# A change to a kernel

A Trainium2 kernel in Tile for eight cores. Each change is traced through the code before it is run; then its result is given, and at the end why.

## The inputs

From the reference program:

~~~python
kernel_name = 'mk_prb_d1_jaxref_r8_114a4e'
~~~

The reference program's inputs, by name, type and shape, before any split over the cores:

~~~text
L0_attn_x: bfloat16 [4, 512, 256]
L0_attn_wq: bfloat16 [256, 2048]
L0_attn_w_down: bfloat16 [256, 128]
L0_attn_w_up: bfloat16 [128, 4096]
L0_attn_wo: bfloat16 [2048, 256]
L0_ffn_gate_w: bfloat16 [8, 256]
L0_ffn_w1: bfloat16 [8, 256, 176]
L0_ffn_w2: bfloat16 [8, 176, 256]
L0_ffn_w3: bfloat16 [8, 256, 176]
L0_ffn_sw1: bfloat16 [256, 176]
L0_ffn_sw2: bfloat16 [176, 256]
L0_ffn_sw3: bfloat16 [256, 176]
~~~

## The kernel

This version passes the check below.

~~~python
import numpy as np
import ml_dtypes
import concourse.bass as bass
import concourse.tile as tile
from concourse import mybir
from concourse.masks import make_identity
from concourse.kernels.custom_comms.operand import get_peer_info
from concourse.libnrt import ArmIdentity
BF = mybir.dt.bfloat16
F32 = mybir.dt.float32
U32 = mybir.dt.uint32
ACTF = mybir.ActivationFunctionType
ALU = mybir.AluOpType
ET = mybir.EngineType
def input_shard_spec():
    return {
        "L0_attn_x": (("core_a", "core_b"), None, None),
        "L0_attn_wq": (None, "hbm"),
        "L0_attn_w_up": (None, "hbm"),
        "L0_attn_wo": ("hbm", None),
        "L0_ffn_w1": ("hbm", None, None),
        "L0_ffn_w3": ("hbm", None, None),
        "L0_ffn_w2": ("hbm", None, None),
        "L0_ffn_sw1": (None, "hbm"),
        "L0_ffn_sw3": (None, "hbm"),
        "L0_ffn_sw2": ("hbm", None),
    }
def rope_tables():
    inv = 1.0 / 10000.0 ** (np.arange(0, 128, 2, dtype=np.float32) / np.float32(128))
    ang = np.arange(512, dtype=np.float32)[:, None] * inv[None, :].astype(np.float32)
    cos = np.cos(ang).T
    sin = np.sin(ang).T
    cos = np.concatenate([cos, cos], 0).astype(ml_dtypes.bfloat16)
    sin = np.concatenate([sin, sin], 0).astype(ml_dtypes.bfloat16)
    return np.ascontiguousarray(np.stack([cos, sin, -sin], 1))
def kernel(tc, ins, outs):
    nc = tc.nc
    x = ins["L0_attn_x"]
    out = outs[0]
    pid = nc.vector.partition_id()
    cs_dram = nc.inline_tensor(rope_tables(), name="rope_cs")
    from contextlib import ExitStack
    with ExitStack() as st:
        cpool = st.enter_context(tc.sbuf_pool(name="const", bufs=1))
        wpool = st.enter_context(tc.sbuf_pool(name="weights", bufs=1))
        apool = st.enter_context(tc.sbuf_pool(name="acts", bufs=1))
        rpool = st.enter_context(tc.sbuf_pool(name="rope", bufs=2))
        ppool = st.enter_context(tc.sbuf_pool(name="probs", bufs=2))
        opool = st.enter_context(tc.sbuf_pool(name="onorm", bufs=3))
        psp = st.enter_context(tc.psum_pool(name="ps", bufs=8))
        def smt():
            return psp.tile([128, 512], F32, name="bank")
        x_sb = apool.tile([128, 4, 256], BF, name="x_sb")
        xv = x.rearrange("b (i p) d -> p (b i) d", p=128)
        nc.sync.dma_start(x_sb[:, 0:2, :], xv[:, 0:2, :])
        nc.scalar.dma_start(x_sb[:, 2:4, :], xv[:, 2:4, :])
        wd = wpool.tile([128, 2, 128], BF, name="wd")
        nc.sync.dma_start(wd[:], ins["L0_attn_w_down"].rearrange("(p k) c -> p k c", k=2))
        gw_sb = wpool.tile([8, 256], BF, name="gw_sb")
        nc.sync.dma_start(gw_sb[:], ins["L0_ffn_gate_w"][:, :])
        wup = wpool.tile([128, 8, 2, 128], BF, name="wup")
        nc.sync.dma_start(wup[:].rearrange("p h s c -> p (h s c)"), ins["L0_attn_w_up"][:, :])
        wq = wpool.tile([128, 2, 1024], BF, name="wq")
        nc.sync.dma_start(wq[:], ins["L0_attn_wq"].rearrange("(p k) c -> p k c", k=2))
        cs = wpool.tile([128, 3, 512], BF, name="cs")
        nc.sync.dma_start(cs[:], cs_dram[:, :, :])
        w1 = wpool.tile([128, 4, 2, 176], BF, name="w1")
        w3 = wpool.tile([128, 4, 2, 176], BF, name="w3")
        sw1 = wpool.tile([128, 2, 88], BF, name="sw1")
        sw3 = wpool.tile([128, 2, 88], BF, name="sw3")
        nc.sync.dma_start(w1[:], ins["L0_ffn_w1"].rearrange("e (p k) h -> p e k h", k=2))
        nc.sync.dma_start(w3[:], ins["L0_ffn_w3"].rearrange("e (p k) h -> p e k h", k=2))
        nc.sync.dma_start(sw1[:], ins["L0_ffn_sw1"].rearrange("(p k) h -> p k h", k=2))
        nc.sync.dma_start(sw3[:], ins["L0_ffn_sw3"].rearrange("(p k) h -> p k h", k=2))
        wo = wpool.tile([128, 8, 256], BF, name="wo")
        nc.sync.dma_start(wo[:], ins["L0_attn_wo"].rearrange("(h p) d -> p h d", p=128))
        w2 = wpool.tile([128, 7, 256], BF, name="w2")
        w2f = ins["L0_ffn_w2"].rearrange("e h d -> (e h) d")
        sw2 = ins["L0_ffn_sw2"]
        nc.gpsimd.memset(w2[:, 6, :], 0.0)
        nc.sync.dma_start(w2[:, 0:5, :], w2f[0:640, :].rearrange("(j p) d -> p j d", p=128))
        nc.sync.dma_start(w2[0:64, 5, :], w2f[640:704, :])
        nc.sync.dma_start(w2[64:128, 5, :], sw2[0:64, :])
        nc.sync.dma_start(w2[0:24, 6, :], sw2[64:88, :])
        scr = cpool.tile([128, 2], F32, name="scr")
        nc.vector.memset(scr[:], 1.0)
        nc.scalar.activation(scr[:, 0:1], scr[:, 1:2], ACTF.Sqrt)
        ident = cpool.tile([128, 128], BF, name="ident")
        make_identity(nc, ident[:])
        warm = cpool.tile([128, 512], BF, name="warm")
        nc.gpsimd.memset(warm[:], 0.0)
        wps = smt()
        def warmup(n):
            for _ in range(n):
                nc.tensor.matmul(wps[:], lhsT=warm[:, 0:128], rhs=warm[:], start=True, stop=True)
        warmup(3)
        ones = cpool.tile([128, 128], BF, name="ones")
        nc.vector.memset(ones[:], 1.0)
        iota8 = cpool.tile([128, 8], F32, name="iota8")
        nc.gpsimd.iota(iota8[:], pattern=[[1, 8]], base=0, channel_multiplier=0, allow_small_or_imprecise_dtypes=True)
        iown = cpool.tile([128, 4], F32, name="iown")
        nc.vector.tensor_copy(iown[:], iota8[:, bass.ds((pid % 2) * 4, 4)])
        ckv1 = apool.tile([128, 4, 129], BF, name="ckv1")
        nc.vector.memset(ckv1[:, :, 128:129], 1.0)
        def tr_x(src, dst, eng):
            v = src[:].rearrange("p i (d k) -> p i k d", k=2)
            for h in range(2):
                ps = smt()
                pb = ps[:].bitcast(BF)[:, 0:512].rearrange("p (k t) -> p k t", k=2)
                for i in range(2):
                    for k in range(2):
                        nc.tensor.transpose(pb[:, k, i * 128 : (i + 1) * 128], v[:, 2 * h + i, k, :], ident[:])
                eng[h](dst[:, :, h * 256 : h * 256 + 256], pb)
        xT = apool.tile([128, 2, 512], BF, name="xT")
        tr_x(x_sb, xT, [nc.scalar.copy, nc.scalar.copy])
        warmup(4)
        stats = apool.tile([128, 4, 6], F32, name="stats")
        mv = apool.tile([128, 4, 2], F32, name="mv")
        for i in range(4):
            nc.vector.bn_stats(stats[:, i, :], x_sb[:, i, :])
            nc.vector.bn_aggr(mv[:, i, :], stats[:, i, :])
        vare = apool.tile([128, 4], F32, name="vare")
        nc.vector.tensor_scalar(vare[:], mv[:, :, 1], 1e-5, None, ALU.add)
        sd = apool.tile([128, 4], F32, name="sd")
        nc.scalar.activation(sd[:], vare[:], ACTF.Sqrt)
        rstd = apool.tile([128, 4], F32, name="rstd")
        nc.vector.reciprocal(rstd[:], sd[:])
        xn = apool.tile([128, 4, 256], BF, name="xn")
        for i in range(4):
            nc.vector.tensor_scalar(xn[:, i, :], x_sb[:, i, :], mv[:, i, 0:1], rstd[:, i : i + 1], ALU.subtract, ALU.mult)
        scr2 = cpool.tile([128, 1], F32, name="scr2")
        nc.scalar.activation(scr2[:], sd[:, 0:1], ACTF.Exp, scale=-1.0)
        xnT = apool.tile([128, 2, 512], BF, name="xnT")
        tr_x(xn, xnT, [nc.vector.tensor_copy, nc.vector.tensor_copy])
        gwT = apool.tile([128, 2, 8], BF, name="gwT")
        gps = smt()
        gpb = gps[:].bitcast(BF)[:, 0:16].rearrange("p (k e) -> p k e", k=2)
        gv = gw_sb[:].rearrange("e (d k) -> e k d", k=2)
        for k in range(2):
            nc.tensor.transpose(gpb[:, k, :], gv[:, k, :], ident[0:8, 0:8])
        nc.vector.tensor_copy(gwT[:], gpb)
        lps = smt()
        for k in range(2):
            nc.tensor.matmul(lps[:, 32:40], lhsT=ones[:], rhs=gwT[:, k, :], start=(k == 0), stop=(k == 1))
        for i in range(4):
            for k in range(2):
                nc.tensor.matmul(
                    lps[:, i * 8 : i * 8 + 8], lhsT=xT[:, k, i * 128 : (i + 1) * 128], rhs=gwT[:, k, :], start=(k == 0), stop=(k == 1)
                )
        mG = apool.tile([128, 4, 8], F32, name="mG")
        nc.vector.tensor_tensor(
            mG[:], lps[:, 32:40].unsqueeze(1).to_broadcast([128, 4, 8]), mv[:, :, 0:1].to_broadcast([128, 4, 8]), ALU.mult
        )
        lg = apool.tile([128, 4, 8], F32, name="lg")
        nc.vector.tensor_tensor(lg[:], lps[:, 0:32].rearrange("p (i e) -> p i e", e=8), mG[:], ALU.subtract)
        lg2 = apool.tile([128, 4, 8], F32, name="lg2")
        nc.vector.tensor_tensor(lg2[:], lg[:], rstd[:].unsqueeze(2).to_broadcast([128, 4, 8]), ALU.mult)
        eg = apool.tile([128, 4, 8], F32, name="eg")
        nc.scalar.activation(eg[:], lg2[:], ACTF.Exp, scale=-1.0)
        nc.vector.tensor_scalar(eg[:], eg[:], 1.0, None, ALU.add)
        sg = apool.tile([128, 4, 8], F32, name="sg")
        nc.vector.reciprocal(sg[:], eg[:])
        mx = apool.tile([128, 4, 8], F32, name="mx")
        mi = apool.tile([128, 4, 8], U32, name="mi")
        for i in range(4):
            nc.vector.max(mx[:, i, :], sg[:, i, :])
            nc.vector.max_index(mi[:, i, :], mx[:, i, :], sg[:, i, :])
        mif = apool.tile([128, 4, 2], F32, name="mif")
        nc.vector.tensor_copy(mif[:], mi[:, :, 0:2])
        den = apool.tile([128, 4], F32, name="den")
        nc.vector.scalar_tensor_tensor(den[:], mx[:, :, 0], 1e-20, mx[:, :, 1], ALU.add, ALU.add)
        rden = apool.tile([128, 4], F32, name="rden")
        nc.vector.reciprocal(rden[:], den[:])
        wts = apool.tile([128, 4, 2], F32, name="wts")
        nc.vector.scalar_tensor_tensor(
            wts[:], mx[:, :, 0:2], 1.25, rden[:].unsqueeze(2).to_broadcast([128, 4, 2]), ALU.mult, ALU.mult
        )
        eq = apool.tile([128, 4, 2, 4], F32, name="eq")
        nc.vector.tensor_tensor(
            eq[:], iown[:].unsqueeze(1).unsqueeze(1).to_broadcast([128, 4, 2, 4]), mif[:].unsqueeze(3).to_broadcast([128, 4, 2, 4]), ALU.is_equal
        )
        nc.vector.tensor_tensor(eq[:], eq[:], wts[:].unsqueeze(3).to_broadcast([128, 4, 2, 4]), ALU.mult)
        cown = apool.tile([128, 4, 4], F32, name="cown")
        nc.vector.tensor_tensor(cown[:], eq[:, :, 0, :], eq[:, :, 1, :], ALU.add)
        ckvT = apool.tile([128, 512], BF, name="ckvT")
        ps = smt()
        for k in range(2):
            nc.tensor.matmul(ps[:], lhsT=wd[:, k, :], rhs=xnT[:, k, :], start=(k == 0), stop=(k == 1))
        nc.scalar.copy(ckvT[:], ps[:])
        wk = wpool.tile([128, 4, 2, 2, 64], BF, name="wk")
        for s in range(2):
            nc.gpsimd.tensor_copy(wk[:, :, s], wup[:, :, 0, :].rearrange("p (g a) (c s) -> p g s a c", g=4, s=2)[:, :, s])
        wqv = wq[:].rearrange("p k (g c s) -> p k g s c", g=4, s=2)
        cos_b = cs[:, 0:1, :].to_broadcast([128, 2, 512])
        sin_b = cs[:, 1:3, :]
        rot_all = apool.tile([128, 4, 2, 2, 512], BF, name="rot_all")
        kr_all = rot_all[:, :, 0]
        qr_all = rot_all[:, :, 1]
        def rope(g, w, mm):
            raw = rpool.tile([128, 2, 512], BF, name="raw", bufs=4)
            for h in range(2):
                ps = smt()
                mm(ps, h)
                nc.scalar.copy(raw[:, h, :], ps[:])
            A = rpool.tile([128, 2, 512], BF, name="A", bufs=3)
            B = rpool.tile([128, 2, 512], BF, name="B", bufs=3)
            nc.vector.tensor_tensor(A[:], raw[:], cos_b, ALU.mult)
            (nc.vector if g == 0 else nc.gpsimd).tensor_tensor(B[:], raw[:], sin_b, ALU.mult)
            nc.vector.tensor_tensor(rot_all[:, g, w], A[:], B[:, ::-1, :], ALU.add)
        def proj(g):
            def mmq(ps, h):
                for k in range(2):
                    nc.tensor.matmul(ps[:], lhsT=wqv[:, k, g, h, :], rhs=xnT[:, k, :], start=(k == 0), stop=(k == 1))
            def mmk(ps, h):
                nc.tensor.matmul(ps[:], lhsT=wk[:, g, h].rearrange("p a c -> p (a c)"), rhs=ckvT[:], start=True, stop=True)
            rope(g, 1, mmq)
            rope(g, 0, mmk)
        proj(0)
        ps = smt()
        cb = ps[:].bitcast(BF)[:, 0:512].rearrange("p (i c) -> p i c", c=128)
        for i in range(4):
            nc.tensor.transpose(cb[:, i, :], ckvT[:, i * 128 : (i + 1) * 128], ident[:])
        nc.scalar.copy(ckv1[:, :, 0:128], cb)
        gt = apool.tile([128, 4, 896], BF, name="gt")
        nc.gpsimd.memset(gt[:, :, 792:896], 0.0)
        def moe_up(i, c):
            segs = (0, 1) if c == 0 else (2, 3)
            ts = slice(i * 128, (i + 1) * 128)
            hu = []
            for wt, swt in ((w1, sw1), (w3, sw3)):
                ps = smt()
                hu.append(ps)
                for k in range(2):
                    nc.tensor.matmul(
                        ps[:, 0:352].rearrange("p (e h) -> p e h", e=2),
                        lhsT=xnT[:, k, ts],
                        rhs=wt[:, segs[0] : segs[0] + 2, k, :],
                        start=(k == 0),
                        stop=(k == 1),
                    )
                if c == 1:
                    for k in range(2):
                        nc.tensor.matmul(ps[:, 352:440], lhsT=xnT[:, k, ts], rhs=swt[:, k, :], start=(k == 0), stop=(k == 1))
            hps, ups = hu
            width = 352 if c == 0 else 440
            th = opool.tile([128, 440], F32, name="th", bufs=2)
            nc.scalar.activation(th[:, 0:width], hps[:, 0:width], ACTF.Tanh, scale=0.5)
            sl = opool.tile([128, 440], BF, name="sl")
            nc.vector.scalar_tensor_tensor(sl[:, 0:width], th[:, 0:width], 1.0, hps[:, 0:width], ALU.add, ALU.mult)
            for n, e in enumerate(segs):
                nc.vector.scalar_tensor_tensor(
                    gt[:, i, e * 176 : e * 176 + 176],
                    ups[:, n * 176 : n * 176 + 176],
                    cown[:, i, e : e + 1],
                    sl[:, n * 176 : n * 176 + 176],
                    ALU.mult,
                    ALU.mult,
                )
            if c == 1:
                nc.vector.scalar_tensor_tensor(gt[:, i, 704:792], ups[:, 352:440], 0.5, sl[:, 352:440], ALU.mult, ALU.mult)
        gT = apool.tile([128, 7, 512], BF, name="gT")
        def gtr(m):
            w = 128
            ps = smt()
            pb = ps[:].bitcast(BF)[:, 0:512]
            for i in range(4):
                nc.tensor.transpose(pb[0:w, i * 128 : (i + 1) * 128], gt[:, i, m * 128 : m * 128 + w], ident[:])
            (nc.scalar.copy if m % 2 or m > 3 else nc.vector.tensor_copy)(gT[0:w, m, :], pb[0:w, :])
        wvT = wpool.tile([128, 8, 128], BF, name="wvT")
        wvo = wpool.tile([128, 8, 256], BF, name="wvo")
        def wvo_tr():
            ps = smt()
            pb = ps[:].bitcast(BF).rearrange("p (h l) -> p h l", h=8)
            for h in range(8):
                nc.tensor.transpose(pb[:, h, :], wup[:, h, 1, :], ident[:])
            nc.vector.tensor_copy(wvT[:], pb)
        def wvo_mm(g):
            ps = smt()
            pv = ps[:].rearrange("p (b d) -> p b d", d=256)
            for h in range(2):
                nc.tensor.matmul(pv[:, h, :], lhsT=wvT[:, g * 2 + h, :], rhs=wo[:, g * 2 + h, :], start=True, stop=True)
            nc.scalar.copy(wvo[:, g * 2 : g * 2 + 2, :], pv)
        oT = apool.tile([128, 8, 512], BF, name="oT")
        ri_all = apool.tile([128, 4, 4, 2], F32, name="ri_all")
        SCALE = 128.0 ** -0.5
        pts = [None] * 4
        POFF = [0, 512, 1024, 896]
        def scores(g):
            pt = ppool.tile([128, 2, 1280], BF, name="pt")
            pts[g] = pt
            for js in ((0,), (1, 3), (2,)):
                scs = [smt(), smt()]
                o0 = POFF[js[0]]
                n = 0
                for j in js:
                    w = 512 - 128 * j
                    for s in range(2):
                        for a in range(2):
                            pr = slice(a * 64, a * 64 + 64)
                            nc.tensor.matmul(
                                scs[a][:, n : n + w],
                                lhsT=kr_all[pr, g, s, j * 128 : (j + 1) * 128],
                                rhs=qr_all[pr, g, s, j * 128 : 512],
                                start=(s == 0),
                                stop=(s == 1),
                            )
                    n += w
                for a in range(2):
                    nc.scalar.activation(pt[:, a, o0 : o0 + n], scs[a][:, 0:n], ACTF.Exp, scale=SCALE)
                for j in js:
                    dg = pt[:, :, POFF[j] : POFF[j] + 128]
                    nc.gpsimd.affine_select(dg, dg, pattern=[[0, 2], [1, 128]], compare_op=ALU.is_ge, fill=0.0, base=0, channel_multiplier=-1)
        def attv(g, i):
            pt = pts[g]
            av = smt()
            for a in range(2):
                for j in range(i + 1):
                    c0 = POFF[j] + (i - j) * 128
                    nc.tensor.matmul(
                        av[:, a * 129 : a * 129 + 129],
                        lhsT=pt[:, a, c0 : c0 + 128],
                        rhs=ckv1[:, j, :],
                        start=(j == 0),
                        stop=(j == i),
                    )
            avv = av[:, 0:258].rearrange("p (a c) -> p a c", c=129)
            ri = ri_all[:, g, i, :]
            nc.vector.reciprocal(ri, avv[:, :, 128])
            on = opool.tile([128, 2, 128], BF, name="on")
            nc.vector.tensor_tensor(on[:], avv[:, :, 0:128], ri.unsqueeze(2).to_broadcast([128, 2, 128]), ALU.mult)
            ab = av[:].bitcast(BF)[:, 768:1024].rearrange("p (a t) -> p a t", a=2)
            for a in range(2):
                nc.tensor.transpose(ab[:, a, :], on[:, a, :], ident[:])
            nc.scalar.copy(oT[:, 2 * g : 2 * g + 2, i * 128 : (i + 1) * 128], ab)
        base = apool.tile([128, 4, 256], F32, name="base")
        part = apool.tile([128, 4, 256], BF, name="part")
        pos = [None] * 4
        def out_a(i):
            po = smt()
            pos[i] = po
            ts = slice(i * 128, (i + 1) * 128)
            for m in range(7):
                w = 128
                nc.tensor.matmul(po[:, 0:256], lhsT=gT[0:w, m, ts], rhs=w2[0:w, m, :], start=(m == 0), stop=(m == 6))
        def out_base(i):
            nc.vector.scalar_tensor_tensor(base[:, i, :], x_sb[:, i, :], 0.5, pos[i][:, 0:256], ALU.mult, ALU.add)
        def out_b(i):
            po = smt()
            ts = slice(i * 128, (i + 1) * 128)
            for h in range(8):
                nc.tensor.matmul(po[:, 0:256], lhsT=oT[:, h, ts], rhs=wvo[:, h, :], start=(h == 0), stop=(h == 7))
            nc.vector.tensor_tensor(part[:, i, :], base[:, i, :], po[:, 0:256], ALU.add)
        def safe_attention():
            with tc.For_i(0, 4) as g:
                with tc.For_i(0, 4) as i:
                    ql = opool.tile([128, 2, 128], BF, name="ql")
                    nc.vector.tensor_copy(ql[:], qr_all[:, bass.ds(g, 1), :, bass.ds(i * 128, 128)].rearrange("p o s t -> p (o s) t"))
                    kl = opool.tile([128, 2, 512], BF, name="kl")
                    nc.vector.tensor_copy(kl[:], kr_all[:, bass.ds(g, 1), :, :].rearrange("p o s t -> p (o s) t"))
                    sc = smt()
                    av = smt()
                    for a in range(2):
                        pr = slice(a * 64, a * 64 + 64)
                        for s in range(2):
                            nc.tensor.matmul(
                                sc[:],
                                lhsT=ql[pr, s, :],
                                rhs=kl[pr, s, :],
                                start=(s == 0),
                                stop=(s == 1),
                            )
                        sf = rpool.tile([128, 512], F32, name="sf")
                        nc.vector.tensor_tensor(sf[:], sc[:], negm[:, bass.ds(384 - i * 128, 512)], ALU.add)
                        nm = opool.tile([128, 1], F32, name="nm")
                        nc.vector.reduce_max(nm[:], sf[:], axis=mybir.AxisListType.X)
                        nc.vector.tensor_scalar(nm[:], nm[:], -SCALE, None, ALU.mult)
                        pf = opool.tile([128, 512], BF, name="pf")
                        nc.scalar.activation(pf[:], sf[:], ACTF.Exp, bias=nm[:], scale=SCALE)
                        tb = sc[:].bitcast(BF)
                        for j in range(4):
                            nc.tensor.transpose(tb[:, j * 128 : (j + 1) * 128], pf[:, j * 128 : (j + 1) * 128], ident[:])
                        pT = opool.tile([128, 512], BF, name="pT")
                        nc.vector.tensor_copy(pT[:], tb[:, 0:512])
                        for j in range(4):
                            nc.tensor.matmul(
                                av[:, 0:129], lhsT=pT[:, j * 128 : (j + 1) * 128], rhs=ckv1[:, j, :], start=(j == 0), stop=(j == 3)
                            )
                        rs = opool.tile([128, 1], F32, name="rs")
                        nc.vector.reciprocal(rs[:], av[:, 128:129])
                        o1 = opool.tile([128, 128], BF, name="o1")
                        nc.vector.tensor_scalar(o1[:], av[:, 0:128], rs[:], None, ALU.mult)
                        ob = av[:].bitcast(BF)[:, 768:896]
                        nc.tensor.transpose(ob, o1[:], ident[:])
                        nc.vector.tensor_copy(oT[:, bass.ds(g * 2 + a, 1), bass.ds(i * 128, 128)].rearrange("p o t -> p (o t)"), ob)
        proj(1)
        scores(0)
        moe_up(0, 0)
        proj(2)
        moe_up(0, 1)
        scores(1)
        for i in range(4):
            attv(0, i)
        moe_up(1, 0)
        proj(3)
        moe_up(1, 1)
        scores(2)
        wvo_tr()
        for i in range(4):
            attv(1, i)
        moe_up(2, 0)
        moe_up(2, 1)
        wvo_mm(0)
        wvo_mm(1)
        wvo_mm(2)
        wvo_mm(3)
        scores(3)
        negm = cpool.tile([128, 896], F32, name="negm")
        nc.gpsimd.memset(negm[:], 0.0)
        nc.gpsimd.affine_select(negm[:], negm[:], pattern=[[-1, 896]], compare_op=ALU.is_ge, fill=-1e37, base=384, channel_multiplier=1)
        moe_up(3, 0)
        for i in range(4):
            attv(2, i)
        moe_up(3, 1)
        gtr(0)
        gtr(1)
        for i in range(4):
            attv(3, i)
        gtr(2)
        gtr(3)
        gtr(4)
        gtr(5)
        gtr(6)
        rif = ri_all[:].rearrange("p a b c -> p (a b c)")
        rcl = apool.tile([128, 32], F32, name="rcl")
        nc.vector.tensor_scalar(rcl[:], rif, 1e-25, 1e25, ALU.max, ALU.min)
        bad = apool.tile([128, 32], BF, name="bad")
        nc.vector.tensor_tensor(bad[:], rcl[:], rif, ALU.not_equal)
        bps = smt()
        nc.tensor.matmul(bps[0:1, 0:32], lhsT=ones[:, 0:1], rhs=bad[:], start=True, stop=True)
        flag = apool.tile([1, 1], mybir.dt.int32, name="flag")
        nc.vector.reduce_max(flag[:], bps[0:1, 0:32], axis=mybir.AxisListType.X)
        for i in range(4):
            out_a(i)
        with tc.manual_schedule(engines={ET.DVE}):
            unsafe = nc.values_load(flag[0:1, 0:1], min_val=0, max_val=128)
            with tc.If(unsafe > 0):
                safe_attention()
            for i in range(4):
                out_base(i)
            for i in range(4):
                out_b(i)
        recv = apool.tile([128, 8, 1024], BF, name="recv")
        fin = apool.tile([128, 4, 4, 256], BF, name="fin")
        outv = out.rearrange("b (i p) d -> p i b d", p=128)
        with tc.collective(replica_groups=[list(range(8))], shared_outs=[recv[:]], sems=4) as cc:
            sems = cc.sems
            by_logical = {ArmIdentity(k, n=128).logical: ArmIdentity(k, n=128) for k in range(128)}
            for arm in tc.SwitchCoreId([ET.Pool, ET.DVE, ET.SP], n=128):
                r = arm.logical % 8
                home = arm.logical - r
                if r == 0:
                    total = 0
                    for q in range(1, 8):
                        total += get_peer_info(by_logical[home + q].pa, arm.pa).peer_dma_mask.bit_count()
                    cc.wait_entry_barrier(synchronizes=[recv[:]])
                    rv = recv[:].rearrange("p (b s) c -> p s b c", s=2)
                    for i in range(4):
                        cs_ = slice(i * 256, i * 256 + 256)
                        cc.wait_inc(sems[i], total, acquire=[recv[:, :, cs_]])
                        nc.vector.tensor_tensor(fin[:, i, 0, :], part[:, i, :], recv[:, 1, cs_], ALU.add)
                        nc.vector.tensor_tensor(fin[:, i, 1, :], recv[:, 2, cs_], recv[:, 3, cs_], ALU.add)
                        nc.sync.dma_start(outv[:, i, 0:2], fin[:, i, 0:2])
                        nc.vector.tensor_tensor(fin[:, i, 2:4, :], rv[:, 0, 2:4, cs_], rv[:, 1, 2:4, cs_], ALU.add)
                        nc.sync.dma_start(outv[:, i, 2:4], fin[:, i, 2:4])
                else:
                    to = get_peer_info(arm.pa, by_logical[home].pa)
                    for i in range(4):
                        cc.remote_dma(
                            recv[:, r, i * 256 : i * 256 + 256],
                            part[:, i, :],
                            remote_sem=sems[i],
                            pid=to.peer_pid,
                            routing_id=to.peer_routing_id,
                            dma_engine_mask=to.peer_dma_mask,
                        )
~~~

## The check

Each version is built for the chip and then run in the instruction-level simulator with its race detector on. The run must end, and the outputs must be finite and agree with the reference within bounds. A version can fail by a data race, a semaphore race, a deadlock, NaN or inf, wrong values, a read of memory that it has not written, or a refusal by the build. The simulator fills memory that was never written with NaN and refuses most reads of bytes that still belong to an earlier tile. Tile gives a tile its slot at its first write; tiles of one tag take their slots in the order in which the code first writes them, while other ready work may be reordered; a deadlock over slots is found when the kernel is built.

## Change 1, to the kernel above

~~~diff
--- before.py
+++ after.py
@@ -47,9 +47,12 @@
         rpool = st.enter_context(tc.sbuf_pool(name="rope", bufs=2))
         ppool = st.enter_context(tc.sbuf_pool(name="probs", bufs=2))
         opool = st.enter_context(tc.sbuf_pool(name="onorm", bufs=3))
-        psp = st.enter_context(tc.psum_pool(name="ps", bufs=8))
+        psp = st.enter_context(tc.psum_pool(name="ps", bufs=5))
+        psm = st.enter_context(tc.psum_pool(name="psm", bufs=3))
         def smt():
             return psp.tile([128, 512], F32, name="bank")
+        def fill():
+            return psm.tile([128, 512], F32, name="fbank")
         x_sb = apool.tile([128, 4, 256], BF, name="x_sb")
         xv = x.rearrange("b (i p) d -> p (b i) d", p=128)
         nc.sync.dma_start(x_sb[:, 0:2, :], xv[:, 0:2, :])
@@ -261,7 +264,7 @@
         gT = apool.tile([128, 7, 512], BF, name="gT")
         def gtr(m):
             w = 128
-            ps = smt()
+            ps = fill()
             pb = ps[:].bitcast(BF)[:, 0:512]
             for i in range(4):
                 nc.tensor.transpose(pb[0:w, i * 128 : (i + 1) * 128], gt[:, i, m * 128 : m * 128 + w], ident[:])
@@ -269,13 +272,13 @@
         wvT = wpool.tile([128, 8, 128], BF, name="wvT")
         wvo = wpool.tile([128, 8, 256], BF, name="wvo")
         def wvo_tr():
-            ps = smt()
+            ps = fill()
             pb = ps[:].bitcast(BF).rearrange("p (h l) -> p h l", h=8)
             for h in range(8):
                 nc.tensor.transpose(pb[:, h, :], wup[:, h, 1, :], ident[:])
             nc.vector.tensor_copy(wvT[:], pb)
         def wvo_mm(g):
-            ps = smt()
+            ps = fill()
             pv = ps[:].rearrange("p (b d) -> p b d", d=256)
             for h in range(2):
                 nc.tensor.matmul(pv[:, h, :], lhsT=wvT[:, g * 2 + h, :], rhs=wo[:, g * 2 + h, :], start=True, stop=True)
@@ -312,7 +315,7 @@
                     nc.gpsimd.affine_select(dg, dg, pattern=[[0, 2], [1, 128]], compare_op=ALU.is_ge, fill=0.0, base=0, channel_multiplier=-1)
         def attv(g, i):
             pt = pts[g]
-            av = smt()
+            av = fill()
             for a in range(2):
                 for j in range(i + 1):
                     c0 = POFF[j] + (i - j) * 128
@@ -336,7 +339,7 @@
         part = apool.tile([128, 4, 256], BF, name="part")
         pos = [None] * 4
         def out_a(i):
-            po = smt()
+            po = smt() if i < 2 else fill()
             pos[i] = po
             ts = slice(i * 128, (i + 1) * 128)
             for m in range(7):
@@ -392,39 +395,39 @@
                         ob = av[:].bitcast(BF)[:, 768:896]
                         nc.tensor.transpose(ob, o1[:], ident[:])
                         nc.vector.tensor_copy(oT[:, bass.ds(g * 2 + a, 1), bass.ds(i * 128, 128)].rearrange("p o t -> p (o t)"), ob)
+        moe_up(0, 0)
         proj(1)
         scores(0)
-        moe_up(0, 0)
+        moe_up(0, 1)
         proj(2)
-        moe_up(0, 1)
+        moe_up(1, 0)
         scores(1)
         for i in range(4):
             attv(0, i)
-        moe_up(1, 0)
+        moe_up(1, 1)
         proj(3)
-        moe_up(1, 1)
+        moe_up(2, 0)
         scores(2)
         wvo_tr()
         for i in range(4):
             attv(1, i)
-        moe_up(2, 0)
         moe_up(2, 1)
         wvo_mm(0)
         wvo_mm(1)
         wvo_mm(2)
         wvo_mm(3)
+        moe_up(3, 0)
         scores(3)
         negm = cpool.tile([128, 896], F32, name="negm")
         nc.gpsimd.memset(negm[:], 0.0)
         nc.gpsimd.affine_select(negm[:], negm[:], pattern=[[-1, 896]], compare_op=ALU.is_ge, fill=-1e37, base=384, channel_multiplier=1)
-        moe_up(3, 0)
         for i in range(4):
             attv(2, i)
         moe_up(3, 1)
+        for i in range(4):
+            attv(3, i)
         gtr(0)
         gtr(1)
-        for i in range(4):
-            attv(3, i)
         gtr(2)
         gtr(3)
         gtr(4)
~~~

### Trace

1. The hunks in order.
 - Pools: `psp` goes from `bufs=8` to `bufs=5`. A new `psm` has `bufs=3`, tag `fbank`, and `fill()` returns a [128, 512] F32 tile from it.
 - `gtr`: its `ps` moves from `bank` to `fbank`.
 - `wvo_tr` and `wvo_mm`: the same move.
 - `attv`: `av` moves to `fbank`.
 - `out_a`: `po` is `bank` for i = 0, 1 and `fbank` for i = 2, 3.
 - Call order: the `moe_up` calls come earlier relative to `proj` and `scores`. `gtr(0)` and `gtr(1)` now follow `attv(3, i)`.

2. PSUM space. One tile is 512 × 4 = 2048 bytes per partition, which is one bank. The pools take 5 × 2048 + 3 × 2048 = 16384 bytes. The Trainium skill gives PSUM 8 banks of 2 KiB per partition, so the sum is exact and nothing is left over. No other PSUM pool is opened, so the allocation fits. SBUF pools are untouched.

3. Operands of the moved tiles. `fill()` has the shape and dtype of `smt()`, so `ps[:].bitcast(BF)[:, 0:512]`, `rearrange("p (h l) -> p h l", h=8)` over 1024 BF elements, and `ab` at BF columns 768:1024 stay inside one bank. Their readers are `nc.vector` and `nc.scalar`, which may read PSUM; no gpsimd operand becomes PSUM.

4. Does any moved `moe_up` read something not yet produced? `moe_up(0, 0)` now precedes `proj(1)`. It reads `xnT`, `w1`, `w3`, `cown` and writes `gt`, and all of these are made or declared above the function. `gt[:, :, 792:896]` is zeroed before, disjoint from the written 0:792. The new list is (0,0), (0,1), (1,0), (1,1), (2,0), (2,1), (3,0), (3,1): eight calls, none lost. Each `gtr(m)` reads all four i of `gt`, and the first stands after `moe_up(3, 1)`. Columns c=0 give 0:352 and c=1 give 352:792, so all 896 columns are written.

5. Does any moved `attv` or `wvo` call read early? `attv(g, i)` still follows `scores(g)`, and `ckv1` is filled before all of them. `scores(1)` follows `proj(1)`, `scores(2)` follows `proj(2)`, and `scores(3)` follows `proj(3)`. `wvo_mm` follows `wvo_tr`. `ri_all` is complete after `attv(3, 3)`, ahead of `rcl`.

6. Slots of `bank` run by hand.
 - First trips: `wps` holds slot 1 through `warmup(4)`; `tr_x(x_sb)` takes two more. Nothing needed by `warmup` waits on a later bank, so `wps` goes.
 - Middle: `moe_up` holds two (`hps`, `ups`), freed by the Tanh and the `scalar_tensor_tensor` lines. Those need `cown`, which comes from `lps`, an earlier bank. `rope` holds one at a time per half and frees it by `nc.scalar.copy(raw[:, h, :], ps[:])`. `scores` holds two per js group.
 - Five slots cover the widest single step, two.

7. Could a `bank` holder wait on `fbank` while the reverse also holds? `scores(2)` fills `scs`, then its Exp must first write the third `pt`, and `pt` has two slots. The slot of `pt` 0 is freed when `attv(0, 3)` has read it. That needs `fbank` tiles, `on` slots and `ckv1`. The earlier `fbank` holders are `attv(0, 0..2)`, which finish with the copy into `oT` and want no new bank. `scores(3)` likewise waits for `attv(1, 3)`, behind `wvo_tr`, whose tile needs only `wup` and `ident`. The edge goes from `bank` to `fbank` only here.

8. Reverse edge: does an `fbank` holder wait for a later `bank`? `gtr(0)` may write its first transpose before `moe_up(3, 1)` has its banks, and then waits for it. `moe_up(3, 1)` needs two `bank` slots after `scores(3)`. `scores(3)` waits for `attv(1)`, which precedes `gtr` in tag order. So the banks free up. `gtr` tiles then leave by copies into `gT`; seven of them through three slots pass in turn.

9. Tail. The `bank` order is `bps`, `pos[0]`, `pos[1]`, `sc`, `av`, then four `po` of `out_b`. `pos[0]` and `pos[1]` live until `out_base`, which stands after the If. At the If: 2 for pos, 2 for `sc` and `av`, and at most 1 for `bps`, total 5. `bps` is also released by the `reduce_max` into `flag`, which `values_load` follows. So the If can always get its two slots.

10. Does the manual DVE order stop at `out_base(2)`? `pos[2]` and `pos[3]` are the last `fbank` tiles, after `gtr(6)`. Their slots come from `gtr` tiles freed by scalar copies, or by DVE copies at m = 0 and 2, which the code places before the manual block. They need nothing from the If. If the If is placed ahead of their matmuls, `out_base(2)` only waits for PE, and PE waits for no later DVE work.

11. `out_b`: `po` 0, 1 and 2 take the slots left by `bps`, `sc` and `av`. `po` 3 needs `pos[0]`, freed by `out_base(0)`, which precedes every `out_b` add on DVE. The chain is acyclic.

12. Accumulation bits. The Trainium skill says a `first_mm` clears the bits of the whole bank in the written quadrants. In `attv`, group a=0 is finished before a=1 starts, and the transposes follow the matmuls and overwrite. `out_a` has one group of seven per tile. Live tiles never share a bank, so moving tiles to another pool mixes no groups, and Tile orders engines per tile.

13. Communication code, `part`, `recv` and `sems` are unchanged; `part` is still written for all four i before the collective.

14. Weighing: the riskiest new arrangement is the five-slot `bank` pool with `pos[0]` and `pos[1]` held across the If. It closes by the count of five, and by `nc.vector.reduce_max(flag[:], bps[0:1, 0:32], ...)` freeing `bps`. The cross-tag waits run one way at each point. No wrong read or cycle was found; the forecast is a pass, with a slot deadlock as the remaining doubt.

Verdict before the run: it passes the check (chance of passing: 88 in 100).

### Result

The version passed the check.

## Why change 1 passed

A near version deadlocked:

~~~text
concourse.bass_interp.DeadlockException: Deadlock detected!
Tile bank_1000 (needed by I-971, BassTileConditionalBlock from kernel.py::449) is waiting for a slot of tag 'bank' (without tag= or offset=, a tile's tag is its name) of pool 'ps' (bufs=5); only 4 of that tag's slots are held (by bank_923, bank_931, bank_939, bank_947), but this control-flow block can't start until as many are free as its body uses.
If the tiles on a line above must be live at the same time, raise bufs= for their tag or give some of them another tag.
[cut]
~~~

From that version to this one:

~~~diff
--- before.py
+++ after.py
@@ -340,5 +340,5 @@
         pos = [None] * 4
         def out_a(i):
-            po = smt()
+            po = smt() if i < 2 else fill()
             pos[i] = po
             ts = slice(i * 128, (i + 1) * 128)
~~~

Shrinking `bank` to five slots could most easily have broken at `with tc.If(unsafe > 0):`. `safe_attention` needs two `bank` tiles, `sc` and `av`. The results of `out_a` stay live across the If, because `out_base(i)`, which reads `pos[i]`, stands after it in the manually ordered DVE block.

The line `po = smt() if i < 2 else fill()` keeps it right. Two `bank` slots are held and, once `bps` is gone, three remain, one more than the body needs. While `bps` lives, exactly two remain, and `flag`, which `values_load` needs, releases it anyway.

The near version had `po = smt()`. Its message shows `bank_923`, `bank_931`, `bank_939` and `bank_947` holding four of five slots; these are the four `po` tiles of `out_a`, the only `bank` tiles that the code writes before the block and reads after it. One slot was free, and `BassTileConditionalBlock` "can't start until as many are free as its body uses". The readers that would free them come after the block, so the wait is circular. The deciding rule, that a control-flow block needs its body's slots free before it starts, comes from the message. The counts come from the code. The old pool of eight hid this: eight less four leaves four.

`pos[2]` and `pos[3]` fit in `fbank`, which the If body never uses.

On a chip. No chip run of this version is shown, and a pass in the simulator leaves that open.

The trace in hindsight. Step 9 decided it: two `pos`, two for `sc` and `av`, and at most one `bps` make five, and the recount agrees.

Step 7 is false in "The edge goes from `bank` to `fbank` only here". `out_a(0)` holds a `bank` tile while its matmuls read `gT`, up to m = 6, made by `gtr` in `fbank`; `out_b` likewise reads `oT`, made by `attv`. No cycle follows, since those `fbank` tiles are earlier in the code and their copies need no later bank.

Step 8 names only `gtr` as an `fbank` holder that waits on `bank`; an `attv(g, i)` tile, once begun, can also wait for `pt` parts from later `scs` banks. Step 8 is also false in saying that `gtr(0)` waits for `moe_up(3, 1)`: `gtr(0)` reads columns 0:128 of `gt`, which the c = 0 calls write, and the first to need `moe_up(3, 1)` is `gtr(2)`, with columns 256:384. The step's conclusion stands.

The result settles the slot-deadlock doubt of step 14.

To carry over. When a PSUM tag's `bufs` is cut and tiles of that tag are written before an If and read after it in a manually ordered block, as here, count them and add the tiles that the If body takes; the sum must fit, because the block starts only when its body's slots are free.
